# Macaron block: routed experts, attention, routed experts, state-space scan, routed low-rank adapters

A Trainium2 kernel in Tile, and a series of changes to it. Each change is traced through the code, then its result is given.

The kernel keeps 1024 token rows in the SBUF tile `x` and adds each sublayer's result to them; `expert_ffn` is called twice, once before `attention` and once before `mamba`. In `expert_ffn` the router ranks two experts per token, lays the 2048 pairs out in up to 23 slot tiles of 128 rows, and computes for each slot tile the token rows and the expert. A loop over slot tiles gathers rows by indirect DMA from GpSimd into `xs`, transposes them on TensorE into PSUM, copies them to `xt` on ScalarE, multiplies by the expert's weights, and stores `y` to the DRAM tile `outs`. `collect` later gathers each token's two rows from `outs` and `add_pair` adds them to `x`. All ordering between engines and all slot reuse in the pools come from the tile framework, which tracks who writes and reads each tile.

## The inputs

The reference program's inputs, by name, type and shape:

~~~text
L0_attn_hidden_states: float32 [1, 1024, 512]
L0_attn_wq: float32 [512, 6144]
L0_attn_wkv: float32 [512, 8256]
L0_attn_wo: float32 [4096, 512]
L0_ffn_W_gate: float32 [512, 8]
L0_ffn_b_gate: float32 [8]
L0_ffn_W_e: float32 [8, 512, 512]
L0_ffn_b_e: float32 [8, 512]
L1_attn_in_proj_w: float32 [10304, 512]
L1_attn_conv_weight: float32 [6144, 4]
L1_attn_conv_bias: float32 [6144]
L1_attn_dt_bias: float32 [64]
L1_attn_A_log: float32 [64]
L1_attn_D: float32 [64]
L1_attn_norm_weight: float32 [4096]
L1_attn_out_proj_w: float32 [512, 4096]
L1_ffn_W_up: float32 [512, 512]
L1_ffn_gate_w: float32 [4, 512]
L1_ffn_expert_bias: float32 [4]
L1_ffn_lora_A: float32 [4, 8, 512]
L1_ffn_lora_B: float32 [4, 512, 8]
~~~

## The kernel

This version passes the check below. Parts that the changes do not touch are left out, as marked.

~~~python
from contextlib import ExitStack
import concourse.bass as bass
import concourse.tile as tile
from concourse import mybir
from concourse.masks import (
    make_causal_mask,
    make_identity,
    make_lower_triangular,
    make_upper_triangular,
)
from concourse._compat import with_exitstack
F32 = mybir.dt.float32
BF16 = mybir.dt.bfloat16
I32 = mybir.dt.int32
U32 = mybir.dt.uint32
AF = mybir.ActivationFunctionType
ALU = mybir.AluOpType
AX = mybir.AxisListType
PSUM = bass.MemoryType.PSUM
P = 128
S = 1024
D = 512
NT = S // P
KT = D // P
EPS = 1e-5
AH = 32
ADN = 128
ADQ = 192
HG = 4
NE = 8
NS = 2 * S // P + NE - 1
NE1 = 4
RANK = 8
MH = 64
MP = 64
MN = 128
MG = 8
MI = MH * MP
HPG = MH // MG
NCH = S // P
class Tiles:
    def __init__(self, *steps):
        self.steps = steps
        self.under_way = []
        self.fed = 0
    def step(self, feed=True):
        for item in self.under_way:
            t, k = item
            if self.steps[k] is not None:
                self.steps[k](t)
            item[1] += 1
        if feed and self.fed < NT:
            self.steps[0](self.fed)
            self.under_way.append([self.fed, 1])
            self.fed += 1
        self.under_way = [i for i in self.under_way if i[1] < len(self.steps)]
    def flush(self):
        self.step()
        while self.under_way:
            self.step()
@with_exitstack
def macaron_kernel(
    ctx: ExitStack,
    tc: tile.TileContext,
    x_in: bass.AP,
# ... lines 66 to 84 left out
):
    nc = tc.nc
    const = ctx.enter_context(tc.tile_pool(name="const", bufs=1))
    wpool = ctx.enter_context(tc.tile_pool(name="wpool", bufs=4))
    lnp = ctx.enter_context(tc.tile_pool(name="lnp", bufs=2))
    pbig = ctx.enter_context(tc.tile_pool(name="pbig", bufs=2, space=PSUM))
    psml = ctx.enter_context(tc.tile_pool(name="psml", bufs=4, space=PSUM))
    dram = ctx.enter_context(tc.tile_pool(name="dram", bufs=1, space=bass.MemoryType.DRAM))
    rows = dram.tile([S, D], F32, tag="rows", name="rows")
    outs = dram.tile([NS * P, D], F32, tag="outs", name="outs")
    dram = ctx.enter_context(tc.tile_pool(name="dram", bufs=1, space=bass.MemoryType.DRAM))
    decay = [
        dram.tile([NCH // 2, 2, MH * P], F32, tag=f"decay{q}", name="decay")
        for q in range(2)
    ]
    x = const.tile([P, NT, D], F32, tag="x", name="x")
    hT = const.tile([P, KT, S], F32, tag="hT", name="hT")
    x_src = x_in.rearrange("(t p) d -> p t d", p=P)
    for t in range(NT):
        (nc.sync, nc.scalar)[t % 2].dma_start(x[:, t, :], x_src[:, t, :])
    ident = const.tile([P, P], F32, tag="ident", name="ident")
    make_identity(nc, ident)
    neg_half = const.tile([P, 1], F32, tag="neg_half", name="neg_half")
    nc.gpsimd.memset(neg_half, -0.5)
    ones = const.tile([P, P], F32, tag="ones", name="ones")
    nc.gpsimd.memset(ones, 1.0)
    rank8 = const.tile([P, NE], F32, tag="rank8", name="rank8")
    for e in range(NE):
        nc.gpsimd.memset(rank8[:, e : e + 1], float(NE - e))
    gate_w = const.tile([P, KT, NE], F32, tag="gate_w", name="gate_w")
    nc.scalar.dma_start(gate_w, w_gate.rearrange("(k p) e -> p k e", p=P))
    gate_b = const.tile([P, NE], F32, tag="gate_b", name="gate_b")
    nc.scalar.dma_start(gate_b, b_gate.partition_broadcast(P))
    lg = const.tile([P, NT, NE], F32, tag="lg", name="lg")
    slot = [
        const.tile([P, NT], U32, tag=f"slot{i}", name="slot_i") for i in range(2)
    ]
    def weights(src, name):
        w = wpool.tile([P, KT, D], F32, tag="w", name=name)
        nc.sync.dma_start(w, src.rearrange("(k p) c -> p k c", p=P))
        return w
    def rsqrt(dst, src, scale, eps, n):
        nc.vector.tensor_scalar(dst, src, scale, eps, ALU.mult, ALU.add)
        return nc.gpsimd.tensor_tensor(dst, dst, neg_half.to_broadcast([P, n]), ALU.pow)
    def transposes(src, n):
        ps = psml.tile([P, 512], F32, tag="ps", name="ps_tr")
        for i in range(n):
            nc.tensor.transpose(ps[:, i * P : (i + 1) * P], src(i), ident)
        return ps
    def normalize(t, keep=False, pin=False, own=None):
        st = lnp.tile([P, 6], F32, tag="st", name="ln_st")
        nc.vector.bn_stats(st, x[:, t, :])
        mv = lnp.tile([P, 2], F32, tag="mv", name="ln_mv")
        nc.vector.bn_aggr(mv, st)
        rs = lnp.tile([P, 1], F32, tag="rs", name="ln_rs")
# ... lines 140 to 142 left out
        if own is None:
            xn = lnp.tile([P, D], F32, tag="xn", name="ln_xn")
        else:
            xn = own.tile([P, D], F32, tag="own", name="xn_own")
# ... lines 147 to 150 left out
    def transpose_h(t):
        xn = normal.pop(t)
        ps = transposes(lambda i: xn[:, i * P : (i + 1) * P], KT)
        nc.scalar.copy(
            hT[:, :, t * P : (t + 1) * P], ps.rearrange("p (k c) -> p k c", k=KT)
        )
    normal = {}
    narrow = {}
    unit2 = const.tile([P, MP], F32, tag="unit2", name="unit2")
    halves = [const.tile([P, P], F32, tag=f"half{i}", name="halves") for i in range(2)]
# ... lines 161 to 164 left out
    def narrow_by_columns(t, w, n):
        ps = psml.tile([P, 512], F32, tag="ps", name="ps_nc")
        for k in range(KT):
            nc.tensor.matmul(
                ps[(k % 2) * MP : (k % 2) * MP + n, :P],
# ... lines 170 to 176 left out
        if n == MP:
            nc.scalar.copy(nt, ps[:, :P])
        else:
            for i in range(2):
                nc.scalar.copy(nt[i * MP : i * MP + n, :], ps[i * MP : i * MP + n, :P])
        narrow[t] = nt
    def narrow_by_rows(t, n):
        ps = psml.tile([P, 512], F32, tag="ps", name="ps_nr")
        nc.tensor.matmul(
            ps[:, :n], lhsT=narrow.pop(t), rhs=unit2[:, :n], start=True, stop=True
        )
        return ps
    def first_of_max(pool, lg, n, tag):
        tiles = lg.shape[1]
        full = [P, tiles, n]
        rk = rank8[:, NE - n : NE].unsqueeze(1).to_broadcast(full)
        m = pool.tile([P, tiles], F32, tag=f"{tag}m", name=f"{tag}_m")
        nc.vector.tensor_reduce(m, lg, AX.X, ALU.max)
        eq = pool.tile(full, F32, tag=f"{tag}eq", name=f"{tag}_eq")
        nc.vector.tensor_tensor(eq, lg, m.unsqueeze(2).to_broadcast(full), ALU.is_equal)
        nc.vector.tensor_tensor(eq, eq, rk, ALU.mult)
        first = pool.tile([P, tiles], F32, tag=f"{tag}f", name=f"{tag}_f")
        nc.vector.tensor_reduce(first, eq, AX.X, ALU.max)
        sel = pool.tile(full, F32, tag=f"{tag}sel", name=f"{tag}_sel")
        nc.vector.tensor_tensor(
            sel, rk, first.unsqueeze(2).to_broadcast(full), ALU.is_equal
        )
        return sel
    def project(ps, cols, w, c0, n, t0):
        for k in range(KT):
            nc.tensor.matmul(
                ps[:, cols : cols + n],
                lhsT=w[:, k, c0 : c0 + P],
                rhs=hT[:, k, t0 : t0 + n],
                start=(k == 0),
                stop=(k == KT - 1),
            )
    def tokens_times(ps, t, w, n, last=True):
        for k in range(KT):
            nc.tensor.matmul(
                ps[:, :n],
                lhsT=hT[:, k, t * P : (t + 1) * P],
                rhs=w[:, k, :n],
                start=(k == 0),
                stop=(last and k == KT - 1),
            )
    def products(mm, c11, c12, c21, c22):
        shape = list(c11.shape[1:])
        def bank(name):
            ps = psml.tile([P, 512], F32, tag="ps", name=name)
            return ps, ps if len(shape) == 1 else ps.rearrange(
                "p (a b) -> p a b", b=shape[-1]
            )
# ... lines 230 to 249 left out
    def gates(t):
        ps = narrow_by_rows(t, NE)
        nc.vector.tensor_tensor(lg[:, t, :], ps[:, :NE], gate_b, ALU.add)
    def gate_steps(own=None):
        return (
            lambda t: normalize(t, True, own=own),
            transpose_h,
            None,
            lambda t: narrow_by_columns(t, gate_w, NE),
            gates,
        )
    def expert_ffn(tag, before_rows, meanwhile, behind_weights=lambda: None):
        with tc.tile_pool(name=f"{tag}wa", bufs=1) as wap, tc.tile_pool(
            name=f"{tag}r", bufs=1
        ) as rp, tc.tile_pool(name=f"{tag}w", bufs=3) as wk:
            w_all = wap.tile([P, NE, KT, D], F32, tag="w_all", name="w_all")
            b_all = wap.tile([P, NE, D], F32, tag="b_all", name="b_all")
            for e in range(NE):
                nc.sync.dma_start(
                    w_all[:, e, :, :], w_e[e].rearrange("(k p) c -> p k c", p=P)
                )
                if e % 4 == 3:
                    for b in range(e - 3, e + 1):
                        nc.sync.dma_start(b_all[:, b, :], b_e[b].partition_broadcast(P))
            behind_weights()
            lanes = rp.tile([P, P], F32, tag="lanes", name="lanes")
            steps = rp.tile([P, NS + 1], F32, tag="steps", name="steps")
            counts = rp.tile([P, P], I32, tag="counts", name="counts")
            nc.gpsimd.iota(counts, pattern=[[1, P]], base=0, channel_multiplier=0)
            nc.gpsimd.tensor_copy(lanes, counts)
            nc.gpsimd.tensor_scalar(steps, lanes[:, : NS + 1], float(P), None, ALU.mult)
            lane = rp.tile([P, 1], F32, tag="lane", name="lane")
            lane_i = rp.tile([P, 1], I32, tag="lane_i", name="lane_i")
            nc.gpsimd.iota(lane_i, pattern=[[0, 1]], base=0, channel_multiplier=1)
            nc.gpsimd.tensor_copy(lane, lane_i)
            ones_b = rp.tile([P, P], BF16, tag="ones_b", name="ones_b")
            nc.gpsimd.tensor_copy(ones_b, ones)
            at_most = rp.tile([P, P], F32, tag="at_most", name="at_most")
            make_lower_triangular(nc, at_most, val=-1.0, diag=True)
            at_most_b = rp.tile([P, P], BF16, tag="at_most_b", name="at_most_b")
            nc.gpsimd.tensor_copy(at_most_b, at_most)
            by_e = [P, NE, NT]
            going_on = rp.tile(by_e, F32, tag="going_on", name="going_on")
            nc.gpsimd.memset(going_on, 1.0)
            nc.gpsimd.memset(going_on[:, :, 0:1], 0.0)
            before_rows()
            sel1 = first_of_max(rp, lg, NE, "a")
            rest = rp.tile([P, NT, NE], F32, tag="rest", name="rest")
            nc.vector.scalar_tensor_tensor(rest, sel1, -3e38, lg, ALU.mult, ALU.add)
            sel2 = first_of_max(rp, rest, NE, "b")
            both = rp.tile(by_e, BF16, tag="both", name="both")
# ... lines 301 to 303 left out
            sums = rp.tile(by_e, BF16, tag="sums", name="sums")
# ... lines 305 to 312 left out
            ps = psml.tile([P, 512], F32, tag="ps", name="ps_rank")
# ... lines 314 to 331 left out
            more = rp.tile(by_e, F32, tag="more", name="more")
# ... lines 333 to 338 left out
            nt = rp.tile([P, NE], F32, tag="nt", name="n_tiles")
            nc.vector.tensor_reduce(nt, more, AX.X, ALU.add)
            nc.vector.tensor_scalar(nt, nt, 1.0, None, ALU.max)
            ends = rp.tile([P, NE], F32, tag="ends", name="ends")
            nc.vector.tensor_tensor_scan(
                ends, ones[:, :NE], nt, 0.0, ALU.mult, ALU.add
            )
            base = rp.tile([P, NE], F32, tag="base", name="base")
            nc.vector.tensor_tensor(base, ends, nt, ALU.subtract)
            at = rp.tile([P, NT, NE], F32, tag="at", name="at")
            nc.vector.scalar_tensor_tensor(
# ... lines 350 to 356 left out
            pos = rp.tile([P, 2, NT], F32, tag="pos", name="pos")
            for i, sel in enumerate((sel1, sel2)):
                mine = rp.tile([P, NT, NE], F32, tag=f"mine{i}", name="mine")
# ... lines 360 to 363 left out
            past = rp.tile([P, n2, NS + 1], F32, tag="past", name="past_s")
            nc.vector.tensor_tensor(
                past,
                flat.unsqueeze(2).to_broadcast([P, n2, NS + 1]),
                steps.unsqueeze(1).to_broadcast([P, n2, NS + 1]),
                ALU.is_ge,
            )
            tile_of = rp.tile([P, n2], F32, tag="tile_of", name="tile_of")
            nc.vector.tensor_reduce(tile_of, past[:, :, 1:], AX.X, ALU.add)
            row_of = rp.tile([P, n2], F32, tag="row_of", name="row_of")
# ... lines 374 to 376 left out
            inn = rp.tile([P, n2, NS], F32, tag="inn", name="in_s")
            nc.vector.tensor_tensor(
                inn, past[:, :, :NS], past[:, :, 1:], ALU.subtract
            )
            what = rp.tile([P, n2, 2, NS], BF16, tag="what", name="what")
            nc.vector.tensor_tensor(
                what[:, :, 0, :].rearrange("p (i t) s -> p i t s", i=2),
                inn.rearrange("p (i t) s -> p i t s", i=2),
                lanes[:, :NT].unsqueeze(1).unsqueeze(3).to_broadcast([P, 2, NT, NS]),
                ALU.mult,
            )
            nc.vector.tensor_scalar(what[:, :, 1, :], inn, lane, None, ALU.mult)
            at_row = rp.tile([P, n2, P], BF16, tag="at_row", name="at_row")
            ps = psml.tile([P, 512], F32, tag="ps", name="ps_slot")
            for j in range(n2):
# ... lines 392 to 394 left out
                nc.tensor.matmul(
                    ps[:, : 2 * NS],
                    lhsT=at_row[:, j, :],
                    rhs=what[:, j, :, :].rearrange("p i s -> p (i s)"),
# ... lines 399 to 401 left out
            lane_of = rp.tile([P, NS], F32, tag="lane_of", name="lane_of")
            nc.vector.tensor_copy(lane_of, ps[:, NS : 2 * NS])
            token = rp.tile([P, NS], U32, tag="token", name="token")
            nc.vector.scalar_tensor_tensor(
                token, ps[:, :NS], float(P), lane_of, ALU.mult, ALU.add
            )
            gathered, turned = {}, {}
            def gather(s):
                xs = wk.tile([P, D], F32, tag="xs", name="xs")
                nc.gpsimd.indirect_dma_start(
                    out=xs,
                    out_offset=None,
                    in_=rows,
                    in_offset=bass.IndirectOffsetOnAxis(ap=token[:, s : s + 1], axis=0),
                    bounds_check=S - 1,
                    oob_is_err=True,
                )
                gathered[s] = xs
            def turn(s):
                xs = gathered.pop(s)
                ps = transposes(lambda i: xs[:, i * P : (i + 1) * P], KT)
                xt = wk.tile([P, KT, P], F32, tag="xt", name="xt_s")
                nc.scalar.copy(xt.rearrange("p k c -> p (k c)"), ps)
                turned[s] = xt
            for s in range(2):
                gather(s)
            past = rp.tile([P, NS, NE], F32, tag="past_e", name="past")
            nc.vector.tensor_tensor(
                past,
                ends.unsqueeze(1).to_broadcast([P, NS, NE]),
                lanes[:, :NS].unsqueeze(2).to_broadcast([P, NS, NE]),
                ALU.is_le,
            )
            of = rp.tile([P, NS], F32, tag="of", name="of_f")
            nc.vector.tensor_reduce(of, past, AX.X, ALU.add)
            nc.vector.tensor_scalar(of, of, float(NE - 1), None, ALU.min)
            of_i = rp.tile([P, NS], I32, tag="of_i", name="of_i")
            nc.vector.tensor_copy(of_i, of)
            for i in range(2):
                nc.vector.tensor_copy(slot[i], pos[:, i, :])
            turn(0)
            for s in range(NS):
                if s + 2 < NS:
                    gather(s + 2)
                if s + 1 < NS:
                    turn(s + 1)
                xt = turned.pop(s)
                low, high = max(0, s - (NS - NE)), min(s, NE - 1)
                ep = nc.tensor.value_load(of_i[0:1, s : s + 1], min_val=low, max_val=high)
                ev = nc.vector.value_load(of_i[0:1, s : s + 1], min_val=low, max_val=high)
                ps = psml.tile([P, 512], F32, tag="ps", name="ps_e")
                for k in range(KT):
                    nc.tensor.matmul(
                        ps,
                        lhsT=xt[:, k, :],
                        rhs=w_all[:, bass.ds(ep, 1), k, :].rearrange("p e c -> p (e c)"),
                        start=(k == 0),
                        stop=(k == KT - 1),
                    )
                y = wk.tile([P, D], F32, tag="y", name="y_e")
# ... lines 462 to 467 left out
                nc.scalar.activation(y, y, AF.Relu, scale=0.25)
                nc.scalar.dma_start(outs[s * P : (s + 1) * P, :], y)
                if s > 3 and s % 2 == 0 and meanwhile:
                    meanwhile.pop(0)()
    pairs = {}
    def collect(make):
        def f(t):
            pair = pairs[t] = make()
            for i in range(2):
                tc.keep_in_program_order(
                    nc.gpsimd.indirect_dma_start(
                        out=pair[:, i, :],
                        out_offset=None,
                        in_=outs,
                        in_offset=bass.IndirectOffsetOnAxis(
                            ap=slot[i][:, t : t + 1], axis=0
                        ),
                        bounds_check=NS * P - 1,
                        oob_is_err=True,
                    )
                )
        return f
    def add_pair(t):
        pair = pairs.pop(t)
        for i in range(2):
            nc.vector.tensor_tensor(x[:, t, :], x[:, t, :], pair[:, i, :], ALU.add)
        normalize(t, pin=True)
    class Lora:
        def __init__(self, pool):
            self.store = False
            self.pool = pool
            self.nz = NE1 * RANK
            self.lg_w = pool.tile([P, KT, self.nz + NE1], F32, tag="lg_w", name="lg_w")
            nc.scalar.dma_start(self.lg_w, lora_gate_t.rearrange("(k p) c -> p k c", p=P))
            self.lb_w = pool.tile([self.nz, D], F32, tag="lb_w", name="lb_w")
            nc.scalar.dma_start(self.lb_w, lora_b)
            self.ebias = pool.tile([P, NE1], F32, tag="ebias", name="ebias")
            nc.scalar.dma_start(self.ebias, exp_bias.partition_broadcast(P))
            self.masked, self.turned = {}, {}
        def load(self):
            self.w = weights(up_wt, "w_up")
        def gate(self, t):
            narrow_by_columns(t, self.lg_w, self.nz + NE1)
        def choose(self, t):
            nz = self.nz
            ps = narrow_by_rows(t, nz + NE1)
            lg = self.pool.tile([P, 1, NE1], F32, tag="lg", name="lg1")
            nc.vector.tensor_tensor(lg[:, 0, :], ps[:, nz : nz + NE1], self.ebias, ALU.add)
            sel = first_of_max(self.pool, lg, NE1, "a")
            zm = self.pool.tile([P, NE1, RANK], F32, tag=f"zm{t % 3}", name="zm")
# ... lines 518 to 524 left out
        def turn(self, t):
            nz = self.nz
            zm = self.masked.pop(t)
            pz = psml.tile([P, 512], F32, tag="ps", name="ps_zt")
            nc.tensor.transpose(pz[:nz, :P], zm.rearrange("p e r -> p (e r)"), ident)
            zt = self.pool.tile([nz, P], F32, tag=f"zt{t % 3}", name="zt")
            nc.scalar.copy(zt, pz[:nz, :P])
            self.turned[t] = zt
        def finish(self, t):
            ps = psml.tile([P, 512], F32, tag="ps", name="ps_up")
            tokens_times(ps, t, self.w, D, last=False)
            nc.tensor.matmul(ps, lhsT=self.turned.pop(t), rhs=self.lb_w, start=False, stop=True)
            nc.vector.scalar_tensor_tensor(
                x[:, t, :], ps, 0.5, x[:, t, :], ALU.mult, ALU.add
            )
            if self.store:
                nc.sync.dma_start(out[t * P : (t + 1) * P, :], x[:, t, :])
        def steps(self):
            return (
                normalize,
                transpose_h,
                None,
                self.gate,
                self.choose,
                self.turn,
                None,
                self.finish,
            )
    def sums(pool, a11, a12, a21, a22, name, later=None):
        n = a11.shape[-1]
        ss = pool.tile([P, 3, 2, n], F32, tag=name, name=name)
# ... lines 556 to 561 left out
        ):
            f = lambda c=c, a=a, b=b, op=op: nc.gpsimd.tensor_tensor(c, a, b, op)
            f() if later is None else later.append(f)
        return {1: a11, 2: a12, 3: s4, 4: a22, 5: s1, 6: s2, 7: a21}
    def load_heads(g):
        c0 = g * HG * ADN
        ld = {"wv": weights(wkv[:, AH * ADN + c0 : AH * ADN + c0 + 512], "w_v")}
        ld["wq"] = wqg = wpool.tile([P, KT, D], F32, tag="w", name="w_q")
        wq_h = wq.rearrange("(k p) (h c) -> p k h c", p=P, c=ADQ)
        for k in range(KT):
            nc.sync.dma_start(
                wqg[:, k, :].rearrange("p (h c) -> p h c", c=ADN),
                wq_h[:, k, g * HG : (g + 1) * HG, :ADN],
            )
        ld["wk"] = weights(wkv[:, c0 : c0 + 512], "w_k")
        ld["wo"] = weights(wo[c0 : c0 + 512, :], "w_o")
        return ld
    def left_of_heads(ld, pool, later=None):
        wqg, wkg = ld["wq"], ld["wk"]
        for half in (wqg[:, :2, :], wqg[:, 2:, :]):
            f = lambda w=half: nc.gpsimd.tensor_scalar(
                w, w, float(ADQ) ** -0.5, None, ALU.mult
            )
            f() if later is None else later.append(f)
        return sums(
            pool, wqg[:, :2, :], wqg[:, 2:, :], wkg[:, :2, :], wkg[:, 2:, :], "sqk", later
        )
    def attention(left, causal, first, after):
        with tc.tile_pool(name="a_v", bufs=2) as vp, tc.tile_pool(
            name="a_qk", bufs=2
        ) as qkp, tc.tile_pool(name="a_p", bufs=3) as pp, tc.tile_pool(
            name="a_pt", bufs=1
        ) as ptp, tc.tile_pool(name="a_o", bufs=5) as op, tc.tile_pool(
            name="a_s", bufs=5
        ) as sp, tc.tile_pool(name="a_c", bufs=1) as cp:
            state = {"pending": [], "out": []}
            v_first = vp.tile([P, NT, 512], F32, tag="v", name="v")
            def first_v(t):
                ps = psml.tile([P, 512], F32, tag="ps", name="ps_v")
                tokens_times(ps, t, first["wv"], 512)
                nc.scalar.copy(v_first[:, t, :], ps)
            def pair():
                both = pp.tile([P, S], F32, tag="pr", name="pair")
                return both.rearrange("p (i d) -> p i d", i=2)
# ... lines 606 to 608 left out
            tt = cp.tile([P, 3, 2, 512], F32, tag="tt", name="tt")
# ... lines 610 to 615 left out
            def scores(qT, kT, qt):
                n = (qt + 1) * P
                if n > 512:
                    ps = pbig.tile([P, S], F32, tag="pb", name="ps_s")
                else:
                    ps = psml.tile([P, 512], F32, tag="ps", name="ps_s")
# ... lines 622 to 633 left out
                nm = sp.tile([P, 1], F32, tag="nm", name="nm")
                nc.vector.tensor_reduce(nm, ps[:, :n], AX.X, ALU.max, negate=True)
                pr = pp.tile([P, S], F32, tag="pr", name="pr")
                sm = sp.tile([P, 1], F32, tag="sm", name="sm")
# ... lines 638 to 641 left out
            def values(v, hh, pT, oT, qg):
                ps = psml.tile([P, 512], F32, tag="ps", name="ps_o")
# ... lines 644 to 654 left out
            def attend(pr, qt, v, hh, pT, oT, after_head):
# ... lines 656 to 669 left out
                if after_head is not None:
                    after_head()
            def flush(depth):
                while len(state["pending"]) > depth:
                    attend(*state["pending"].pop(0))
            def project_out(w, heads, last):
                for t in range(NT):
                    ps = psml.tile([P, 512], F32, tag="ps", name="ps_wo")
# ... lines 678 to 690 left out
            def right_out(w):
                b11, b12 = w[:, :2, :256], w[:, :2, 256:]
                b21, b22 = w[:, 2:, :256], w[:, 2:, 256:]
                ts = cp.tile([P, 3, 2, 256], F32, tag="sv", name="to")
                t1, t2, t4 = (ts[:, i, :, :] for i in range(3))
                for c, a, b in ((t1, b12, b11), (t2, b22, t1), (t4, b21, t2), (b12, b22, b12)):
                    nc.gpsimd.tensor_tensor(c, a, b, ALU.subtract)
                return {1: b11, 2: b21, 3: b22, 4: t4, 5: t1, 6: t2, 7: b12}
            def left_out(heads, r):
# ... lines 700 to 703 left out
                s1, s2 = (lnp.tile([P, D], F32, tag="xn", name="so") for _ in range(2))
                s4 = cp.tile([P, D], F32, tag="s4", name="so4")
# ... lines 706 to 715 left out
            def project_out_7(rt, lf, r):
                pa, pb, pc = (
                    psml.tile([P, 512], F32, tag="ps", name=f"ps_wo{i}").rearrange(
# ... lines 719 to 722 left out
                def mm(ps, i, first=False):
                    for j in range(2):
                        for k in range(2):
                            nc.tensor.matmul(
                                ps[:, j, :],
                                lhsT=lf[i][k][:, j * P : (j + 1) * P],
                                rhs=rt[i][:, k, :],
                                start=(first and j == 0 and k == 0),
                                stop=(k == 1),
                                skip_group_check=not (first and j == 0),
                            )
                def add(t0, c0, ps, js=slice(0, 2)):
                    to = x[:, t0 + 2 * r + js.start : t0 + 2 * r + js.stop, c0 : c0 + 256]
                    nc.vector.tensor_tensor(to, to, ps[:, js, :], ALU.add)
# ... lines 737 to 751 left out
            def queue_out(gr):
                def first_round():
                    project_out_7(gr["right_out"], lf[0], 0)
                    lf.append(left_out(gr["heads"], 1))
                lf = [left_out(gr["heads"], 0)]
                state["out"] = [
                    first_round,
                    lambda: project_out_7(gr["right_out"], lf[1], 1),
                ]
            def begin_group(g, old=None):
# ... lines 762 to 764 left out
                v = vp.tile([P, NT, 512], F32, tag="v", name="v")
# ... lines 766 to 776 left out
                    def mm_v(ps, i, first, last, j=j):
                        for t in range(2):
                            for k in range(2):
                                nc.tensor.matmul(
                                    ps[:, t * 256 : (t + 1) * 256],
                                    lhsT=right[i][:, k, (j + t) * P : (j + t + 1) * P],
                                    rhs=left_v[i][:, k, :],
                                    start=(first and t == 0 and k == 0),
                                    stop=(last and k == 1),
                                    skip_group_check=not (first and t == 0),
                                )
# ... lines 788 to 797 left out
            def begin_head(gr, g, hh):
                hd = {"gr": gr, "g": g, "hh": hh}
                hd["qT"] = qT = qkp.tile([P, S], F32, tag="qT", name="qT")
                hd["kT"] = kT = qkp.tile([P, S], F32, tag="kT", name="kT")
                def mm_qk(ps, i, first, last):
                    for k in range(2):
                        nc.tensor.matmul(
                            ps,
                            lhsT=gr["left"][i][:, k, hh * P : (hh + 1) * P],
                            rhs=right[i][:, k, :],
                            start=(first and k == 0),
                            stop=(last and k == 1),
                            skip_group_check=not first,
                        )
                products(mm_qk, qT[:, :512], qT[:, 512:], kT[:, :512], kT[:, 512:])
                hd["oT"] = oT = op.tile([P, S], F32, tag="oT", name="oT")
                gr["heads"].append(oT)
                return hd
            def query_tile(hd, qt, between=None):
                gr, g, hh = hd["gr"], hd["g"], hd["hh"]
                if qt % 4 == 0:
                    hd["pT"] = ptp.tile([P, qt + 4, 512], F32, tag=f"pT{qt}", name="pT")
# ... lines 820 to 831 left out
            def begin(n):
                g, hh = n // HG, n % HG
                if hh == 0:
                    nxt["group"] = begin_group(g, nxt.get("group"))
                nxt["head"] = begin_head(nxt["group"], g, hh)
# ... lines 837 to 851 left out
    class Scan:
        def __init__(self, pool):
            nct = MI // P
            tile = lambda shape, name: pool.tile(shape, F32, tag=name, name=name)
            self.conv = tile([P, (MI + 2 * MG * MN) // P, 5], "conv")
            self.dsk = tile([P, nct], "dsk")
            self.nwt = tile([P, nct], "nwt")
            self.d_all = tile([P, nct, 2], "d_all")
            self.w_dt = tile([P, KT, MH], "w_dt")
            self.dtb = tile([P, MH], "dtb")
            self.av = tile([P, MH], "av")
        def load(self):
            self.nw_r = lnp.tile([P, D], F32, tag="xn", name="nw_r")[: MI // P, :P]
            for dst, src in (
                (self.av, a_log.partition_broadcast(P)),
                (self.dtb, dt_bias.partition_broadcast(P)),
                (self.d_all.rearrange("p c i -> p (c i)"), d_skip.partition_broadcast(P)),
                (self.w_dt, in_wt[:, 2 * MI + 2 * MG * MN :].rearrange("(k p) h -> p k h", p=P)),
                (self.nw_r, norm_w.rearrange("(c p) -> c p", p=P)),
                (self.conv, conv_p),
            ):
                nc.sync.dma_start(dst, src)
        def ready(self):
            nc.scalar.activation(self.av, self.av, AF.Exp)
            nc.gpsimd.tensor_scalar(self.av, self.av, -1.0, None, ALU.mult)
            for i in range(2):
                half = slice(i * MP, (i + 1) * MP)
                nc.gpsimd.tensor_copy(self.dsk[half, :], self.d_all[half, :, i])
        def turn(self):
            nct = MI // P
            ps = psml.tile([P, 512], F32, tag="ps", name="ps_nw")
            nc.tensor.transpose(ps[:, :nct], self.nw_r, ident[:nct, :nct])
            nc.scalar.copy(self.nwt, ps[:, :nct])
    def mamba(lora, par):
        conv, dsk, nwt, w_dt, dtb, av = par.conv, par.dsk, par.nwt, par.w_dt, par.dtb, par.av
        nct = MI // P
        with ExitStack() as ms:
            mc = ms.enter_context(tc.tile_pool(name="m_c", bufs=1))
            upper = mc.tile([P, P], F32, tag="upper", name="upper")
            make_upper_triangular(nc, upper, val=1.0, diag=True)
            after = mc.tile([P, P], F32, tag="after", name="after")
            make_lower_triangular(nc, after, val=1.0, diag=False)
            dtp = mc.tile([P, NCH, MH], F32, tag="dtp", name="dtp")
            erev = mc.tile([P, NCH, MH], F32, tag="erev", name="erev")
            etot = mc.tile([P, NCH, MH], F32, tag="etot", name="etot")
            eye8 = mc.tile([P, HPG, P], F32, tag="eye8", name="eye8")
            nc.vector.tensor_copy(eye8, ident.unsqueeze(1).to_broadcast([P, HPG, P]))
            bcp = ms.enter_context(tc.tile_pool(name="m_bc", bufs=2))
            bp = ms.enter_context(tc.tile_pool(name="m_b", bufs=1))
            with tc.tile_pool(name="m_dt", bufs=1) as dp, tc.tile_pool(
                name="m_pair", bufs=3
            ) as pairp:
                nh = NCH // 2
                full = [P, nh, MH]
                def pair():
                    return pairp.tile([P, 2, D], F32, tag="pair", name="pair")
                zs = [dp.tile(full, F32, tag=f"z{q}", name="dt_z") for q in range(2)]
                def steps_of_time(q):
                    z, ch = zs[q], slice(q * nh, (q + 1) * nh)
                    ez = dp.tile(full, F32, tag="ez", name="dt_e")
                    nc.vector.scalar_tensor_tensor(ez, z, -1.0, z, ALU.mult, ALU.min)
                    nc.scalar.activation(ez, ez, AF.Exp)
                    u = dp.tile(full, F32, tag="u", name="dt_u")
                    nc.vector.tensor_scalar(u, ez, 1.0, None, ALU.add)
                    lnu = dp.tile(full, F32, tag="lnu", name="dt_ln")
                    nc.scalar.activation(lnu, u, AF.Ln)
                    nc.vector.tensor_scalar(u, u, -1.0, None, ALU.add)
                    flat = dp.tile(full, F32, tag="flat", name="dt_flat")
# ... lines 920 to 928 left out
                    dta = dp.tile(full, F32, tag="dta", name="dta")
# ... lines 930 to 933 left out
                    ecum = dp.tile(full, F32, tag="ecum", name="ecum")
# ... lines 935 to 939 left out
                    ):
                        ps = psml.tile([P, 512], F32, tag="ps", name="ps_cum")
# ... lines 942 to 951 left out
                    da = dp.tile(full, F32, tag="da", name="da")
                    nc.scalar.activation(da, dta, AF.Exp)
                    dat = dp.tile([MH, nh, 2, P], F32, tag="dat", name="dat")
                    for i, src in ((0, da), (1, ecum)):
                        ps = psml.tile([P, 512], F32, tag="ps", name="ps_da")
# ... lines 957 to 969 left out
                def add_bias(t):
                    ps = narrow_by_rows(t, MH)
                    nc.vector.tensor_tensor(
                        zs[t // nh][:, t % nh, :], ps[:, :MH], dtb, ALU.add
                    )
                    if t % nh == nh - 1:
                        steps_of_time(t // nh)
# ... lines 977 to 989 left out
            w2 = ms.enter_context(tc.tile_pool(name="m_w2", bufs=2))
            ep = ms.enter_context(tc.tile_pool(name="m_e", bufs=2))
            heads = [P, HPG, MP]
            def as_heads(a):
                return a.rearrange("p (h d) -> p h d", d=MP)
            def load_group(g):
                gr = {"g": g, "state": None}
                gr["w_bc"] = w_bc = wpool.tile([P, KT, D], F32, tag="w", name="w_bc")
# ... lines 998 to 1013 left out
                gr["hist"] = bcp.tile([P, 6, 3], F32, tag="hist", name="hist")
# ... lines 1015 to 1040 left out
            def begin_unit(gr, hf):
                g = gr["g"]
                un = {"gr": gr, "hf": hf, "g": g, "last": (g, hf) == (MG - 1, 1)}
                un["bT"] = bp.tile([P, half], F32, tag="bT", name="bT")
                un["cT"] = bcp.tile([P, half], F32, tag="cT", name="cT")
                un["btok"] = bcp.tile([P, 4, P], F32, tag="btok", name="btok")
                un["gt"] = bcp.tile([P, 4, P], F32, tag="gt", name="gt")
                un["xc"] = bcp.tile([P, 4, half], F32, tag="xc", name="xc")
                un["xd"] = bcp.tile([P, 4, half], F32, tag="xd", name="xd")
                un["sg"] = bcp.tile([P, 4, half], F32, tag="sg", name="sg")
                return un
            def project_pair(un, j):
                gr, g, hf = un["gr"], un["g"], un["hf"]
                ps = pbig.tile([P, S], F32, tag="pb", name="ps_in")
# ... lines 1055 to 1086 left out
            def finish_bc(un):
# ... lines 1088 to 1090 left out
                ps = psml.tile([P, 512], F32, tag="ps", name="ps_bc")
# ... lines 1092 to 1102 left out
            def per_head(a, un, i):
                c, h0 = 4 * un["hf"] + i, un["g"] * HPG
                return a[:, c, h0 : h0 + HPG].unsqueeze(2).to_broadcast(heads)
            def prepare(un, i):
                c, h0 = 4 * un["hf"] + i, un["g"] * HPG
                tok = slice(i * P, (i + 1) * P)
                dd = ep.tile([P, 2, HPG * P], F32, tag="dd", name="dd")
# ... lines 1110 to 1114 left out
                e = ep.tile([P, HPG, P], F32, tag="e", name="e_seg")
# ... lines 1116 to 1127 left out
                xdt = w2.tile([P, D], F32, tag="xdt", name="xdt")
# ... lines 1129 to 1132 left out
                if c < NCH - 1:
                    xw = w2.tile([P, D], F32, tag="xw", name="xw")
# ... lines 1135 to 1138 left out
                if c > 0:
                    cs = ep.tile([P, HPG, P], F32, tag="cs", name="cs")
# ... lines 1141 to 1147 left out
            def scan(un, i, e, xdt, xw, cs):
# ... lines 1149 to 1151 left out
                py = psml.tile([P, 512], F32, tag="ps", name="ps_y")
                terms = [(xdt, e)] + ([(before, cs)] if before is not None else [])
                for n, (left, right) in enumerate(terms):
                    for h in range(HPG):
                        r0 = (h % 2) * MP
                        nc.tensor.matmul(
                            py[r0 : r0 + MP, (h // 2) * P : (h // 2 + 1) * P],
                            lhsT=left[:, h * MP : (h + 1) * MP],
                            rhs=right[:, h, :],
                            start=(n == 0 and h < 2),
                            stop=True,
                            skip_group_check=not (n == 0 and h < 2),
                        )
                y = w2.tile([P, 4, P], F32, tag="y", name="y_m")
# ... lines 1166 to 1168 left out
                sq = w2.tile([P, 4, P], F32, tag="sq", name="sq")
                nc.scalar.activation(sq, y, AF.Square)
                yg = w2.tile([P, 4, P], F32, tag="yg", name="yg")
                nc.vector.tensor_tensor(yg, y, un["sg"][:, :, tok], ALU.mult)
                if c < NCH - 1:
                    pst = psml.tile([P, 512], F32, tag="ps", name="ps_st")
# ... lines 1175 to 1177 left out
                    st = w2.tile([P, D], F32, tag="state", name="state")
                    if before is None:
                        nc.vector.tensor_copy(st, pst)
                    else:
                        nc.gpsimd.tensor_tensor(
                            as_heads(st), as_heads(before), per_head(etot, un, i), ALU.mult
# ... lines 1184 to 1186 left out
                n = 4
                if not un["last"]:
                    nc.gpsimd.tensor_tensor(sq[:, :2, :], sq[:, :2, :], sq[:, 2:, :], ALU.add)
                    nc.gpsimd.tensor_tensor(sq[:, 0, :], sq[:, 0, :], sq[:, 1, :], ALU.add)
                    n = 1
                return un, c, yg, sq, n
            def project_out(un, c, yg, sq, n):
                w_o = un["gr"]["w_o"]
                pss = psml.tile([P, 512], F32, tag="ps", name="ps_ss")
# ... lines 1196 to 1203 left out
                ss = w2.tile([P, 1], F32, tag="ss", name="ss")
                rsqrt(ss, pss[:, :1], 1.0 / D, EPS, 1)
                po = psml.tile([P, 512], F32, tag="ps", name="ps_out")
# ... lines 1207 to 1212 left out
                )
            after = Tiles(*lora.steps())
            units = [(g, hf) for g in range(MG) for hf in range(2)]
            gr = load_group(0)
            un = begin_unit(gr, 0)
            for j in range(5):
                project_pair(un, j)
                if j == 1:
                    finish_bc(un)
            ready = prepare(un, 0)
            plan = ((0, 1), (2,), (3,), (4,))
            for n, _ in enumerate(units):
# ... lines 1225 to 1230 left out
                for i in range(4):
                    done = scan(un, i, *ready)
                    if nxt is not None:
                        for j in plan[i]:
                            project_pair(nxt, j)
                        if i == 1:
                            finish_bc(nxt)
                    if i < 3:
                        ready = prepare(un, i + 1)
                    elif nxt is not None:
                        ready = prepare(nxt, 0)
                    project_out(*done)
                    if un["g"] == MG - 1:
# ... lines 1244 to 1246 left out
                        elif i == 3:
                            lora.load()
                            lora.store = True
                un = nxt
            after.flush()
    with tc.tile_pool(name="left", bufs=1) as left:
        first, later = {}, []
        causal = left.tile([P, P], F32, tag="causal", name="causal")
        make_causal_mask(nc, causal, mask_val=-1e30)
        def load_first():
            first.update(load_heads(0))
            first["left"] = left_of_heads(first, left, later)
        later.append(load_first)
        def gates_of_input():
            with tc.tile_pool(name="own", bufs=5) as own:
                Tiles(*gate_steps(own)).flush()
        expert_ffn("f0", gates_of_input, later)
        attention(left, causal, first, Tiles(*gate_steps()))
    with tc.tile_pool(name="lora", bufs=1) as lp:
        lora, par = Lora(lp), Scan(lp)
        expert_ffn("f1", lambda: None, [lora.load, par.ready, par.turn], par.load)
        mamba(lora, par)
def kernel(**inputs):
    import numpy as np
    import concourse.bacc as bacc
    from concourse.bass_utils import run_bass_kernel_spmd
    a = {k: np.asarray(v) for k, v in inputs.items()}
    n_conv = (MI + 2 * MG * MN) // P
    conv_p = np.concatenate(
        [a["L1_attn_conv_weight"], a["L1_attn_conv_bias"][:, None]], axis=1
    )
    laid = {
        "x": a["L0_attn_hidden_states"].reshape(S, D),
        "wq": a["L0_attn_wq"],
        "wkv": a["L0_attn_wkv"],
        "wo": a["L0_attn_wo"],
        "w_gate": a["L0_ffn_W_gate"],
        "b_gate": a["L0_ffn_b_gate"],
        "w_e": a["L0_ffn_W_e"],
        "b_e": a["L0_ffn_b_e"],
        "in_wt": a["L1_attn_in_proj_w"].T,
        "conv_p": conv_p.reshape(n_conv, P, 5).transpose(1, 0, 2),
        "dt_bias": a["L1_attn_dt_bias"],
        "a_log": a["L1_attn_A_log"],
        "d_skip": a["L1_attn_D"],
        "norm_w": a["L1_attn_norm_weight"],
        "out_wt": a["L1_attn_out_proj_w"].T,
        "up_wt": a["L1_ffn_W_up"].T,
        "lora_gate_t": np.concatenate(
            [a["L1_ffn_lora_A"].reshape(NE1 * RANK, D), a["L1_ffn_gate_w"]], axis=0
        ).T,
        "exp_bias": a["L1_ffn_expert_bias"],
        "lora_b": a["L1_ffn_lora_B"].transpose(0, 2, 1).reshape(NE1 * RANK, D),
    }
    nc = bacc.Bacc("TRN2", target_bir_lowering=False, num_devices=1)
    arrays, args = {}, []
    for name, value in laid.items():
        value = np.ascontiguousarray(value)
        arrays[f"in_{name}_dram"] = value
        args.append(
            nc.dram_tensor(
                f"in_{name}_dram", value.shape, mybir.dt.from_np(value.dtype), kind="ExternalInput"
            ).ap()
        )
    args.append(nc.dram_tensor("out_0_dram", (S, D), F32, kind="ExternalOutput").ap())
    with tile.TileContext(nc) as tc:
        macaron_kernel(tc, *args)
    r = run_bass_kernel_spmd(nc, [arrays], core_ids=[0])
    return r.results[0]["out_0_dram"].reshape(1, S, D)
~~~

## The check

Each version is built for the chip and then run in the instruction-level simulator with its race detector on. The run must end, and the outputs must be finite and agree with the reference within bounds. A version can fail by a data race (a PSUM bank conflict among them), a semaphore race, a deadlock, NaN or inf, wrong values, a read of memory that it has not written, or a refusal by the build. The simulator fills memory that was never written with NaN and refuses most reads of bytes that still belong to an earlier tile. Tile gives a tile its slot at its first write; tiles of one tag take their slots in the order in which the code first writes them, while other ready work may be reordered; a deadlock over slots is found when the kernel is built.

## Change 1, to the kernel above

~~~diff
--- before.py
+++ after.py
@@ -29,6 +29,7 @@
 HG = 4
 NE = 8
 NS = 2 * S // P + NE - 1
+NS0 = 2 * S // P
 NE1 = 4
 RANK = 8
 MH = 64
@@ -261,7 +262,7 @@
     def expert_ffn(tag, before_rows, meanwhile, behind_weights=lambda: None):
         with tc.tile_pool(name=f"{tag}wa", bufs=1) as wap, tc.tile_pool(
             name=f"{tag}r", bufs=1
-        ) as rp, tc.tile_pool(name=f"{tag}w", bufs=3) as wk:
+        ) as rp, tc.tile_pool(name=f"{tag}m", bufs=5) as more_rows, tc.tile_pool(name=f"{tag}w", bufs=3) as wk:
             w_all = wap.tile([P, NE, KT, D], F32, tag="w_all", name="w_all")
             b_all = wap.tile([P, NE, D], F32, tag="b_all", name="b_all")
             for e in range(NE):
@@ -272,6 +273,10 @@
                     for b in range(e - 3, e + 1):
                         nc.sync.dma_start(b_all[:, b, :], b_e[b].partition_broadcast(P))
             behind_weights()
+            if tag == "f0":
+                nc.sync.dma_start(
+                    outs[NS0 * P :, :].rearrange("(s p) c -> p s c", p=P), x[:, : NS - NS0, :]
+                )
             lanes = rp.tile([P, P], F32, tag="lanes", name="lanes")
             steps = rp.tile([P, NS + 1], F32, tag="steps", name="steps")
             counts = rp.tile([P, P], I32, tag="counts", name="counts")
@@ -292,7 +297,7 @@
             going_on = rp.tile(by_e, F32, tag="going_on", name="going_on")
             nc.gpsimd.memset(going_on, 1.0)
             nc.gpsimd.memset(going_on[:, :, 0:1], 0.0)
-            before_rows()
+            before_rows(more_rows)
             sel1 = first_of_max(rp, lg, NE, "a")
             rest = rp.tile([P, NT, NE], F32, tag="rest", name="rest")
             nc.vector.scalar_tensor_tensor(rest, sel1, -3e38, lg, ALU.mult, ALU.add)
@@ -407,7 +412,10 @@
             )
             gathered, turned = {}, {}
             def gather(s):
-                xs = wk.tile([P, D], F32, tag="xs", name="xs")
+                if s < NS0 + 3:
+                    xs = wk.tile([P, D], F32, tag="xs", name="xs")
+                else:
+                    xs = more_rows.tile([P, D], F32, tag="own", name="xs_m")
                 nc.gpsimd.indirect_dma_start(
                     out=xs,
                     out_offset=None,
@@ -420,7 +428,10 @@
             def turn(s):
                 xs = gathered.pop(s)
                 ps = transposes(lambda i: xs[:, i * P : (i + 1) * P], KT)
-                xt = wk.tile([P, KT, P], F32, tag="xt", name="xt_s")
+                if s < NS0:
+                    xt = wk.tile([P, KT, P], F32, tag="xt", name="xt_s")
+                else:
+                    xt = xs.rearrange("p (k c) -> p k c", c=P)
                 nc.scalar.copy(xt.rearrange("p k c -> p (k c)"), ps)
                 turned[s] = xt
             for s in range(2):
@@ -440,9 +451,9 @@
             for i in range(2):
                 nc.vector.tensor_copy(slot[i], pos[:, i, :])
             turn(0)
-            for s in range(NS):
-                if s + 2 < NS:
-                    gather(s + 2)
+            n_i = rp.tile([P, 1], I32, tag="n_i", name="n_i")
+            nc.vector.tensor_copy(n_i, ends[:, NE - 1 :])
+            def slot_tile(s):
                 if s + 1 < NS:
                     turn(s + 1)
                 xt = turned.pop(s)
@@ -467,8 +478,25 @@
                 )
                 nc.scalar.activation(y, y, AF.Relu, scale=0.25)
                 nc.scalar.dma_start(outs[s * P : (s + 1) * P, :], y)
+            for s in range(NS0):
+                for i in range(s + 2, NS if s == NS0 - 2 else min(s + 3, NS)):
+                    if i not in gathered and i > 1:
+                        gather(i)
+                slot_tile(s)
                 if s > 3 and s % 2 == 0 and meanwhile:
                     meanwhile.pop(0)()
+            while meanwhile:
+                meanwhile.pop(0)()
+            with ExitStack() as more_tiles:
+                n = nc.values_load(
+                    n_i[0:1, :],
+                    engines=[mybir.EngineType.PE, mybir.EngineType.DVE, mybir.EngineType.Activation, mybir.EngineType.SP],
+                    min_val=NS0,
+                    max_val=NS,
+                )
+                for s in range(NS0, NS):
+                    more_tiles.enter_context(tc.If(n > s))
+                    slot_tile(s)
     pairs = {}
     def collect(make):
         def f(t):
@@ -1257,14 +1285,13 @@
             first.update(load_heads(0))
             first["left"] = left_of_heads(first, left, later)
         later.append(load_first)
-        def gates_of_input():
-            with tc.tile_pool(name="own", bufs=5) as own:
-                Tiles(*gate_steps(own)).flush()
+        def gates_of_input(own):
+            Tiles(*gate_steps(own)).flush()
         expert_ffn("f0", gates_of_input, later)
         attention(left, causal, first, Tiles(*gate_steps()))
     with tc.tile_pool(name="lora", bufs=1) as lp:
         lora, par = Lora(lp), Scan(lp)
-        expert_ffn("f1", lambda: None, [lora.load, par.ready, par.turn], par.load)
+        expert_ffn("f1", lambda own: None, [lora.load, par.ready, par.turn], par.load)
         mamba(lora, par)
 def kernel(**inputs):
     import numpy as np
~~~

It always runs the first NS0 slot tiles, nests the rest under `tc.If(n > s)`, gathers their rows beforehand into `wk` and `more_rows`, turns those rows in place, and prefills the tail of `outs` from `x`. Two things are to be checked: whether every row of `outs` that `collect` may read has been written, and whether each early `gather` gets a slot without waiting on a conditional `slot_tile`.

After `behind_weights()`, `f0` sends `x[:, : NS - NS0, :]` to `outs[NS0 * P :, :]`: seven blocks of 128 rows, 2048 to 2943. Rows 0 to 2047 are written by the stores of `slot_tile(0)` to `slot_tile(15)`, which stand outside every `tc.If`. `collect` names all of `outs` as its source, so it is ordered after these writes, and its bound `NS * P - 1` is 2943. Every row within the bound is written. `n_i` copies `ends[:, NE - 1 :]`, the total of tiles, so a tile past 15 is computed exactly when that total exceeds its index.

At `s` = 14 the loop gathers tiles 16 to 22. Tiles 16, 17 and 18 take the three `xs` slots after tiles 13, 14 and 15, whose readers are transposes in unconditional `turn` calls. Tiles 19 to 22 need four of the five `own` slots; the eight earlier `own` tiles of `f0` serve `gates_of_input`, outside any block, and `f1` has none. At `s` = 15 tile 17 is already in `gathered`. Inside the blocks `xt` is a view of `xs` and asks for no slot, and each `y` and `ps` is taken and last read within one `slot_tile`, so none is held across the next block. No gather waits on a block.

Verdict: it passes the check.

Result: the version passed the check.

## Change 2, on top of change 1

~~~diff
--- before.py
+++ after.py
@@ -273,10 +273,6 @@
                     for b in range(e - 3, e + 1):
                         nc.sync.dma_start(b_all[:, b, :], b_e[b].partition_broadcast(P))
             behind_weights()
-            if tag == "f0":
-                nc.sync.dma_start(
-                    outs[NS0 * P :, :].rearrange("(s p) c -> p s c", p=P), x[:, : NS - NS0, :]
-                )
             lanes = rp.tile([P, P], F32, tag="lanes", name="lanes")
             steps = rp.tile([P, NS + 1], F32, tag="steps", name="steps")
             counts = rp.tile([P, P], I32, tag="counts", name="counts")
@@ -483,7 +479,7 @@
                     if i not in gathered and i > 1:
                         gather(i)
                 slot_tile(s)
-                if s > 3 and s % 2 == 0 and meanwhile:
+                if (s > 3 and s % 2 == 0) and meanwhile:
                     meanwhile.pop(0)()
             while meanwhile:
                 meanwhile.pop(0)()
~~~

It drops the DMA that filled the rows of `outs` from `NS0 * P` onward out of `x`, and puts parentheses around part of the `meanwhile` condition. Two things are to be checked: whether the `meanwhile` callbacks still run after the same slot tiles, and whether everything `collect` reads through `in_=outs` has been written when `slot_tile` calls under `tc.If(n > s)` are skipped.

Both forms of the condition are true only when `s > 3`, `s % 2 == 0` and a non-empty `meanwhile` hold together, because `and` associates. Over `range(NS0)` the tests on `s` hold at 4, 6, 8, 10, 12 and 14. In `f0` the first pop is `load_first`, which appends to the same list, and `while meanwhile:` empties what is left before the first block. The callbacks run after the same slot tiles.

Rows of `outs` from 2048 on now have one kind of writer, `slot_tile(16)` to `slot_tile(22)`, and tile `s` runs when `n`, read from `ends[:, NE - 1 :]`, exceeds `s`. `of` counts the experts whose `ends` is at most `s`; from `ends[:, NE - 1]` on the count is 8, which `ALU.min` cuts to 7, so those tiles are padding. An expert's pairs occupy tiles from `base`, which is `ends` minus `nt`, up to `ends`, all below `n`. `collect` fetches only rows named in `slot`, a copy of `pos`, so a skipped tile's rows are never fetched. A tile that runs stores all 128 rows, and the source `outs` orders the gather after the blocks.

Verdict: it passes the check.

Result: the version passed the check.

## Change 3, on top of change 1

~~~diff
--- before.py
+++ after.py
@@ -428,10 +428,7 @@
             def turn(s):
                 xs = gathered.pop(s)
                 ps = transposes(lambda i: xs[:, i * P : (i + 1) * P], KT)
-                if s < NS0:
-                    xt = wk.tile([P, KT, P], F32, tag="xt", name="xt_s")
-                else:
-                    xt = xs.rearrange("p (k c) -> p k c", c=P)
+                xt = wk.tile([P, KT, P], F32, tag="xt", name="xt_s")
                 nc.scalar.copy(xt.rearrange("p k c -> p (k c)"), ps)
                 turned[s] = xt
             for s in range(2):
~~~

It makes `turn` copy every transposed tile into a fresh `xt` tile of `wk`, where slot tiles from NS0 on previously reused `xs` in place. Two things are to be checked: whether three `xt` slots can be released and taken again across the nested `tc.If(n > s)` blocks, and whether `turned` gives each `slot_tile` an `xt` written on every path that reads it.

`wk` is opened with `bufs=3`, so tag `xt` has three slots. `turn(16)` runs in `slot_tile(15)`, outside any block, and its tile is read by matmuls under `n > 16`. `turn(17)` runs inside that block, and its tile is read under `n > 17`; this continues to `turn(22)` in `slot_tile(21)`. `more_tiles.enter_context(tc.If(n > s))` leaves no block before the loop ends, so each block contains all later ones. A block is scheduled as one unit, so a tile taken before it and read inside it comes back only when the block ends.

When the block `n > 17` is due, tile 16 is held until `n > 16` ends and tile 17 until `n > 17` ends. One slot is free, while the body takes `xt` for tiles 18 to 22, five tiles, each held across the next nested block. Tile 16's slot waits for the block that encloses this one, and tile 17's waits for this block itself. Neither can come back first, so the circle is closed.

As for the data, `turned[s + 1]` is set in `slot_tile(s)`, which runs outside every block or in a block that encloses its reader; every path has its `xt`.

Verdict: it deadlocks.

Result: the version deadlocked.

~~~text
DeadlockException: Deadlock detected!
Tile xt_s_1208 (needed by I-1202, BassTileConditionalBlock from kernel.py::487) is waiting for a slot of tag 'xt' of pool 'f0w' (bufs=3); only 2 of that tag's slots are held (by xt_s_1124, xt_s_1173), but this control-flow block can't start until as many are free as its body uses.
If the tiles on a line above must be live at the same time, raise bufs= for their tag or give some of them another tag.
  line 1336, in kernel: with tile.TileContext(nc) as tc:
~~~

## Change 4, on top of change 1

~~~diff
--- before.py
+++ after.py
@@ -412,10 +412,7 @@
             )
             gathered, turned = {}, {}
             def gather(s):
-                if s < NS0 + 3:
-                    xs = wk.tile([P, D], F32, tag="xs", name="xs")
-                else:
-                    xs = more_rows.tile([P, D], F32, tag="own", name="xs_m")
+                xs = wk.tile([P, D], F32, tag="xs", name="xs")
                 nc.gpsimd.indirect_dma_start(
                     out=xs,
                     out_offset=None,
~~~

It makes `gather` take every `xs` tile from `wk`, where the last four gathers previously took theirs from `more_rows`. Two things are to be checked: whether an `xs` tile that `turn` reuses as `xt` keeps its slot until its matmuls have read it, and whether all gathers issued at `s == NS0 - 2` can obtain one of three `xs` slots before the `tc.If(n > s)` blocks.

For `s` of 16 and above `turn` sets `xt = xs.rearrange("p (k c) -> p k c", c=P)`, a view of the gathered tile and not a new one. The matmuls with `lhsT=xt[:, k, :]` are therefore the last readers of that `xs` tile, and its slot stays taken until they have run. The first place holds. For tile 16 those matmuls are in `slot_tile(16)`, under `n > 16`; for tiles 17 and 18 both the turn and the matmuls are inside blocks.

At `s` = 14 the loop issues `gather(16)` to `gather(22)`, seven tiles of tag `xs` against the three slots of `wk`. Tiles 13, 14 and 15 give theirs back after unconditional transposes, and tiles 16, 17 and 18 take them. `gather(19)` is the fourth and needs a slot from one of those three, which only the block `n > 16` can give back. That block is scheduled as one unit and contains `slot_tile(18)`, whose `turn(19)` reads tile 19, so it cannot start before `gather(19)` has written. The gather waits for the block and the block waits for the gather.

Verdict: it deadlocks.

Result: the version deadlocked.

~~~text
DeadlockException: Deadlock detected!
Tile w_v_2280 (needed by I-2281, InstDMACopy from kernel.py::125) is waiting for a slot of tag 'w' of pool 'wpool' (bufs=4); all of that tag's slots are held by w_k_705, w_o_707, w_q_700, w_v_698.
Tile xs_1068 (needed by I-1071, InstDMACopy from kernel.py::416) is waiting for a slot of tag 'xs' (without tag= or offset=, a tile's tag is its name) of pool 'f0w' (bufs=3); all of that tag's slots are held by xs_1056, xs_1060, xs_1064.
If the tiles on a line above must be live at the same time, raise bufs= for their tag or give some of them another tag.
  line 1336, in kernel: with tile.TileContext(nc) as tc:
~~~
